# A change to a kernel

A Trainium2 kernel in raw Bass. Each change is traced through the code before it is run; then its result is given, and at the end why.

## The inputs

From the reference program:

~~~python
kernel_name = 'mk_gps_d1_gnn_r8_d618f6'
~~~

The reference program's inputs, by name, type and shape:

~~~text
x: float32 [6250, 256]
src: int32 [200000]
dst: int32 [200000]
edge_weight: float32 [200000]
L0_gnn_W_self: float32 [256, 256]
L0_gnn_W_neighbor: float32 [256, 256]
L0_gnn_bias: float32 [256]
L0_mix_w_qkv: float32 [1536, 256]
L0_mix_w_out: float32 [256, 512]
L0_mix_b_out: float32 [256]
L0_ffn_Wg: float32 [8, 256]
L0_ffn_bg: float32 [8]
L0_ffn_W1: float32 [8, 1024, 256]
L0_ffn_b1: float32 [8, 1024]
L0_ffn_W2: float32 [8, 256, 1024]
L0_ffn_b2: float32 [8, 256]
~~~

## The kernel

This version passes the check below. Parts that the changes do not touch are left out, as marked.

~~~python
import numpy as np
import concourse.bass as bass
from concourse import mybir
from contextlib import ExitStack
F32 = mybir.dt.float32
I32 = mybir.dt.int32
I16 = mybir.dt.int16
BF16 = mybir.dt.bfloat16
ALU = mybir.AluOpType
ACT = mybir.ActivationFunctionType
AX = mybir.AxisListType
P = 128
# ... lines 13 to 15 left out
D = 256
KD = D // P
EDGES = 200000
GT = 8
RING = 4
GROUPS = RING * -(-EDGES // (P * GT * RING))
ECOLS = GROUPS * GT
ROUNDS = GROUPS // RING
HEAVY = 5
WIDE = 4
WINDOWS = HEAVY * P // WIDE
PER_BLOCK = P // WIDE
PER_TURN = 4
TURNS = PER_BLOCK // PER_TURN
GROUPS_TURN = 3
GROUPS_BLOCK = GROUPS_TURN * TURNS + 2
KV_BLOCK = TURNS + 1
KV_TAIL = TILES - HEAVY * KV_BLOCK
RCOLS = TILES * WIDE
UNROLL = 3
CHUNKP = 98
CHUNKJ = ECOLS // CHUNKP
assert CHUNKP * CHUNKJ == ECOLS
LIGHT_LEAST = -(-(HEAVY * GROUPS_BLOCK + KV_TAIL + 1) // RING)
STREAM = 7
PART = 7
PARTS = TILES // PART
# ... lines 43 to 47 left out
assert ROUNDS % 2 == 1
# ... lines 49 to 117 left out
def graph_layer(nc, x, src, dst, dst_fwd, dst_rev, ew, w_self, w_nb, gnn_bias, w_q, w_kv, w_o, b_out, w_g, b_g, w_1, b_1, w_2, b_2, out):
    ctx = ExitStack()
    with ctx:
# ... lines 121 to 124 left out
        def sem(name):
            return ctx.enter_context(nc.semaphore(name))
# ... lines 127 to 129 left out
        rows = lambda t: t.rearrange("(t p) d -> p t d", p=P)
# ... lines 131 to 133 left out
        before = sb("before", [P, P])
# ... lines 135 to 140 left out
        bias = sb("bias", [P, D])
        bias2 = sb("bias2", [P, D])
# ... lines 143 to 146 left out
        r0tab = sb("r0tab", [1, 1], I32)
# ... lines 148 to 163 left out
        accs = sb("accs", [P, (TILES + 1) * D])
        since = sb("since", [P, P])
        acc = accs[:, :].rearrange("p (t d) -> p t d", d=D)
        early = Arena(big)
        srcs = early.take(ECOLS + 2 * GT, dtype=I32)
        dstf = early.take(ECOLS)
        wts = early.take(ECOLS + UNROLL)
        key = early.take(ECOLS + UNROLL)
        nlo = early.take(ECOLS + UNROLL)
        S = early.take(GT, P)
# ... lines 174 to 189 left out
        dsti = nlo[:, 0:ECOLS].bitcast(I32)
        early.at = at_G
        wn = early.take(KD, D)
# ... lines 193 to 196 left out
        rrow = early.take(3, ROUNDS)
        assert early.at <= at_A
        early.at = at_A
        dfwd = early.take(CHUNKJ * P, dtype=I32)
        drev = early.take(CHUNKJ * P, dtype=I32)
# ... lines 202 to 211 left out
        crow = ends.take(2, CHUNKP + 1)
        cscan = ends.take(2, CHUNKP + 1)
# ... lines 214 to 225 left out
        R = R_[:, :].rearrange("p (r n) -> p r n", n=RCOLS)
# ... lines 227 to 240 left out
        def wait_apart(eng, *waits):
            for w, v in waits:
                wait(eng, w, v)
            if any(not isinstance(v, int) for _, v in waits):
                eng.sem_inc(passed, 1)
        def within(v, low, high):
            return nc.s_assert_within(v, low, high, skip_runtime_bounds_check_because="it follows from the tables")
        def loaded(eng, words, *bounds):
            _, values = nc.values_load_multi_w_load_instructions(
                words, [eng.engine], min_val=0, max_val=MASK,
# ... lines 251 to 254 left out
        def groups_of(eng, g, n):
            words = loaded(eng, gtab[0:1, bass.ds(g * 2, 2 * n + 1)])
# ... lines 257 to 259 left out
        def ends_of(eng, g, n):
            words = [count(eng, v, 0, GROUPS * TILES) for v in loaded(eng, gtab[0:1, bass.ds(g * 2, n + 1, 2)])]
            return [(words[j], within(words[j + 1], 1, GROUPS * TILES)) for j in range(n)]
        def windows_of(eng, W, j0):
            words = loaded(eng, wtab[0:1, bass.ds(W * 2 + 2 * j0, PER_TURN + 3)])
            turns = WINDOWS * ECOLS
            begin = [count(eng, v, 0, turns) for v in words[0::2]]
            return [(j0 + j, begin[j], within(words[2 * j + 1], 0, ECOLS), within(begin[j + 2], 1, turns))
                    for j in range(2)]
        def chunk(eng, kk, pb, f, t):
            return within(eng.snap((kk - pb) * UNROLL + f + t), 0, ECOLS + UNROLL - 1)
# ... lines 271 to 274 left out
        def moments(step, part=slice(0, TILES)):
            me, ve, mo, vo = (st[:, part, i] for i in (1, 2, 4, 5))
            a, b, mu, v = (w[:, part] for w in (tmpa, tmpb, mean, var))
# ... lines 278 to 280 left out
            step(nc.vector.tensor_tensor(a, b, b, ALU.mult))
            step(nc.vector.tensor_scalar(b, a, 0.25, None, ALU.mult))
            step(nc.vector.tensor_tensor(a, ve, vo, ALU.add))
            step(nc.vector.scalar_tensor_tensor(out=v, in0=a, scalar=1.0 / D, in1=b, op0=ALU.mult, op1=ALU.add))
        x_in = [sem(f"x_in{c}") for c in range(7)]
        e_in, w_in, b_in, ed_in = sem("e_in"), sem("w_in"), sem("b_in"), sem("ed_in")
        k_done, k_more = sem("k_done"), sem("k_more")
        v1, v1b, v1c = sem("v1"), sem("v1b"), sem("v1c")
        stats1, std1 = sem("stats1"), sem("std1")
        rng_cols, rng_T, rng_red, rng_row = sem("rng_cols"), sem("rng_T"), sem("rng_red"), sem("rng_row")
        lo_ready, low_row = sem("lo_ready"), sem("low_row")
        xn_ready, xn_read, xT_ready = sem("xn_ready"), sem("xn_read"), sem("xT_ready")
        sup_mm, sup_ready = sem("sup_mm"), sem("sup_ready")
        xT_out = [sem(f"xT_out{s}") for s in range(DEEP)]
        sup_out = [sem(f"sup_out{s}") for s in range(DEEP)]
        reach, reach_row, reach_excl, reach_col = (sem(n) for n in ("reach", "reach_row", "reach_excl", "reach_col"))
        f_in, r_in, s_in = sem("f_in"), sem("r_in"), sem("s_in")
        bias_sum = sem("bias_sum")
# ... lines 299 to 304 stand in the diff
                    sp.wait_ge(sup_ready, t + 1)
                    sp.dma_start(support_d[t * P:(t + 1) * P, :], support[t % DEEP]).then_inc(sup_out[t % DEEP], 16)
                all_stored(sp, xT_out)
                all_stored(sp, sup_out)
                sp.wait_ge(ed_in, 16)
            @block.gpsimd
            def _(pool):
                nc.gpsimd.memset(ident[:, :], 0.0).then_inc(k_done, 1)
                nc.gpsimd.memset(before[:, :], 1.0).then_inc(k_done, 1)
                nc.gpsimd.memset(ones[:, :], 1.0).then_inc(k_done, 1)
                nc.gpsimd.memset(epsc[:, :], EPS).then_inc(k_done, 1)
                nc.gpsimd.iota(iota_i[:, :], pattern=[[1, P]], base=0, channel_multiplier=0).then_inc(k_done, 1)
                pool.wait_ge(k_done, 5)
                nc.gpsimd.affine_select(out=ident[:, :], in_=ident[:, :], compare_op=ALU.not_equal, fill=1.0,
                                        base=0, pattern=[[-1, P]], channel_multiplier=1).then_inc(k_done, 1)
                nc.gpsimd.affine_select(out=before[:, :], in_=before[:, :], compare_op=ALU.is_ge, fill=0.0,
                                        base=-1, pattern=[[1, P]], channel_multiplier=-1).then_inc(k_done, 1)
                nc.gpsimd.tensor_copy(iota[:, :], iota_i[:, :]).then_inc(k_done, 1)
                pool.wait_ge(k_done, 8)
                nc.gpsimd.tensor_scalar(iota8[:, :], iota[:, 0:E], -float(E), None, ALU.add).then_inc(k_done, 1)
                pool.wait_ge(k_done, 9)
                nc.gpsimd.iota(wfirst.bitcast(I32).rearrange("p (b j i) -> p b j i", b=HEAVY, j=TURNS),
                               pattern=[[P, HEAVY], [WIDE, TURNS], [WIDE * TURNS, PER_TURN]], base=0,
                               channel_multiplier=0).then_inc(k_more, 1)
                nc.gpsimd.iota(nodes, pattern=[[1, TILES * P]], base=0, channel_multiplier=0).then_inc(k_more, 1)
                nc.gpsimd.memset(zeros[:, :], 0.0).then_inc(k_more, 1)
                nc.gpsimd.memset(ones_b[:, :], 1.0).then_inc(k_more, 1)
                nc.gpsimd.memset(acc[:, TILES, :], 0.0).then_inc(k_more, 1)
                nc.gpsimd.tensor_scalar(since[:, :], before[:, :], -1.0, 1.0, ALU.mult, ALU.add).then_inc(k_more, 1)
                nc.gpsimd.memset(srcs[:, ECOLS:], 0).then_inc(k_more, 1)
                nc.gpsimd.memset(wts[:, ECOLS:], 0.0).then_inc(k_more, 1)
                nc.gpsimd.memset(nlo[:, ECOLS:], 0.0).then_inc(k_more, 1)
                pool.wait_ge(k_more, 9)
                nc.gpsimd.tensor_copy(wfirst, wfirst.bitcast(I32)).then_inc(k_more, 1)
                pool.wait_ge(k_more, 10)
# ... lines 340 to 371 stand in the diff
                    part = slice(PART * c, PART * (c + 1))
                    nc.scalar.activation(std[:, part], var[:, part], ACT.Sqrt, bias=epsc[:, :], scale=1.0).then_inc(std1, 1)
                def evacuate(t):
                    act.wait_ge(xn_read, t + 1)
                    wait(act, xT_out[t % DEEP], t // DEEP * 16)
                    wait(act, sup_mm, t - DEEP + 1)
                    nc.scalar.activation(flat(turned_x[t % DEEP]), psA[t % 2][:, 0:D], ACT.Copy).then_inc(xT_ready, 1)
                def take_support(t):
                    act.wait_ge(sup_mm, t + 1)
                    wait(act, sup_out[t % DEEP], t // DEEP * 16)
                    nc.scalar.activation(support[t % DEEP], psB[t % 2][:, 0:D], ACT.Copy).then_inc(sup_ready, 1)
                root(0)
                for t in range(TILES):
                    evacuate(t)
                    if t:
                        take_support(t - 1)
                    if t % PART == 4 and t // PART + 1 < PARTS:
# ... lines 389 to 391 left out
            def _(dve):
                step = Steps(dve, v1)
                dve.wait_ge(k_done, 9)
                def stats(c):
                    dve.wait_ge(x_in[c], 16)
                    for t in range(PART * c, PART * (c + 1)):
                        nc.vector.bn_stats(st[:, t, :], acc[:, t, :]).then_inc(v1b, 1)
                    dve.wait_ge(v1b, PART * (c + 1))
                    moments(step, slice(PART * c, PART * (c + 1)))
                    dve.sem_inc(stats1, 1)
                def norms(first, end):
                    for t in range(first, end):
                        if t % PART == 0:
                            part = slice(t, t + PART)
                            dve.wait_ge(std1, t // PART + 1)
                            step(nc.vector.reciprocal(rstd[:, part], std[:, part]))
                        wait(dve, xn_read, t - DEEP + 1)
                        nc.vector.tensor_scalar(xn[:, t % DEEP, :], acc[:, t, :], mean[:, t:t + 1], rstd[:, t:t + 1],
                                                ALU.subtract, ALU.mult).then_inc(xn_ready, 1)
# ... lines 411 to 413 left out
                dve.wait_ge(e_in, 16)
                blk_i = key[:, 0:ECOLS].bitcast(I32)
                step(nc.vector.tensor_scalar(blk_i, dsti, 7, None, ALU.arith_shift_right))
                step(nc.vector.tensor_copy(key[:, 0:ECOLS], blk_i))
                step(nc.vector.tensor_copy(dstf, dsti))
# ... lines 419 to 426 left out
                step(nc.vector.scalar_tensor_tensor(out=key[:, 0:ECOLS], in0=key[:, 0:ECOLS], scalar=float((TILES - 1) * P),
                                                    in1=dstf, op0=ALU.mult, op1=ALU.add))
                step(nc.vector.tensor_scalar(dsti, dsti, P - 1, None, ALU.bitwise_and))
# ... lines 430 to 447 left out
                step(nc.vector.tensor_scalar(rall[:, 0:1], rall[:, 0:1], float(ROUNDS - LIGHT_LEAST), None, ALU.min))
                step(nc.vector.tensor_copy(r0tab[0:1, :], rall[:, 0:1]))
# ... lines 450 to 471 left out
                dve.wait_ge(f_in, 16)
                by_chunk = lambda v: v[0:CHUNKP, :].rearrange("p (j e) -> p j e", e=P)
                low = lambda v: v[0:CHUNKP, :]
                step(nc.vector.tensor_reduce(low(cmax), by_chunk(dfwd), AX.X, ALU.max))
                norms(28, 32)
                stats(5)
                dve.wait_ge(r_in, 16)
                step(nc.vector.tensor_reduce(low(cmin), by_chunk(drev), AX.X, ALU.min))
# ... lines 480 to 483 left out
                all_keys, all_lo, all_src = key[:, 0:ECOLS], nlo[:, 0:ECOLS], srcs[:, 0:ECOLS]
                by_group = dstf.rearrange("p (g t) -> p g t", t=GT)
                low_lanes = psC[1][:, 0:GROUPS].unsqueeze(2).to_broadcast([P, GROUPS, GT])
# ... lines 487 to 492 left out
                step(nc.vector.scalar_tensor_tensor(out=dstf.bitcast(I32), in0=dstf.bitcast(I32), scalar=-P, in1=dsti,
# ... lines 494 to 497 left out
                for i, (op, start) in enumerate(((ALU.max, -1.0), (ALU.min, float(NODES)))):
                    row = crow[0:1, i, 0:CHUNKP]
                    step(nc.vector.tensor_copy(row, psE[0:1, i * CHUNKP:(i + 1) * CHUNKP]))
# ... lines 501 to 504 left out
                dve.wait_ge(s_in, 16)
# ... lines 506 to 511 left out
                step(nc.vector.memset(key[:, ECOLS:], -1.0))
                dve.wait_ge(reach_col, 1)
                step(nc.vector.tensor_copy(low(carry), psE[0:CHUNKP, 0:2]))
# ... lines 515 to 517 left out
            def _(pe):
                pe.wait_ge(k_done, 9)
                pe.wait_ge(w_in, 16)
                def turn(t):
                    pe.wait_ge(xn_ready, t + 1)
# ... lines 523 to 527 left out
                def product(t):
                    pe.wait_ge(xT_ready, t + 1)
                    wait(pe, sup_ready, t - 1)
                    for k in range(KD):
                        last = nc.tensor.matmul(psB[t % 2][:, 0:D], turned_x[t % DEEP][:, k, :], wn[:, k, :],
                                                start=(k == 0), stop=(k == KD - 1))
                    last.then_inc(sup_mm, 1)
                def turns(first, end):
                    for t in range(first, end):
# ... lines 537 to 556 left out
                for i, v in enumerate((pmax, pmin)):
                    last = nc.tensor.matmul(psE[0:1, i * CHUNKP:(i + 1) * CHUNKP], v[0:CHUNKP, CHUNKJ - 1:CHUNKJ],
                                            ident[0:CHUNKP, 0:CHUNKP], start=True, stop=True)
                last.then_inc(reach_row, 1)
                turns(35, TILES)
                product(TILES - 1)
                pe.wait_ge(reach_excl, 1)
                for i in range(2):
                    last = nc.tensor.matmul(psE[0:CHUNKP, i:i + 1], cscan[0:1, i, 0:CHUNKP], ident[0:1, 0:1],
                                            start=True, stop=True)
                last.then_inc(reach_col, 1)
        m_in, g_in = sem("m_in"), sem("g_in")
        xl_in = [sem(f"xl_in{s}") for s in range(PART)]
        kw_in, xk_in = sem("kw_in"), sem("xk_in")
        idx_ready = sem("idx_ready")
        gathered = [sem(f"gathered{s}") for s in range(RING)]
        landed, group_used = sem("landed"), sem("group_used")
        v2, v2k, s_ready, s_used, ps_free = (sem(n) for n in (
# ... lines 575 to 580 stand in the diff
        evicted, applied, apply_added = (sem(n) for n in ("evicted", "applied", "apply_added"))
        summed = [sem(f"summed{s}") for s in range(2)]
        sup_in = [sem(f"sup_in{s}") for s in range(STREAM)]
        sup_used = sem("sup_used")
        part = [p[:, 0:RCOLS] for p in (psD, psE)]
        mark = [p[:, RCOLS:RCOLS + 1] for p in (psD, psE)]
        whole = psC[1][:, 0:D]
        halves = [range(0, 25), range(25, TILES)]
        with nc.Block() as block:
            @block.sync
            def _(sp):
                sp.dma_start(wkv, w_kv.rearrange("(k p) d -> p k d", p=P)).then_inc(kw_in, 16)
                sp.dma_start(wg[:, :, :], w_g.rearrange("(k p) e -> p k e", p=P)).then_inc(g_in, 16)
                sp.dma_start(bg[:, :], b_g.partition_broadcast(P)).then_inc(g_in, 16)
                sp.dma_start(b1T[:, :], b_1).then_inc(g_in, 16)
                def load_x(kt):
                    sp.wait_ge(kv_mm, kt + 1)
                    sp.dma_start(flat(xk), xnT_d[bass.ds(kt, 1), :, :].rearrange("a p d -> (a p) d")).then_inc(xk_in, 16)
                with sp.Fori(0, HEAVY) as b:
                    with sp.Fori(0, KV_BLOCK) as j:
                        load_x(b * KV_BLOCK + j)
                    with sp.Fori(0, TILES // STREAM) as h:
                        for s in range(STREAM):
                            sp.wait_ge(sup_used, b * TILES + h * STREAM + s + 1)
                            sp.dma_start(sup_s[s],
                                         support_d[bass.ds(h * (STREAM * P) + s * P, P), :]).then_inc(sup_in[s], 16)
                with sp.Fori(HEAVY * KV_BLOCK, TILES) as kt:
                    load_x(kt)
# ... lines 609 to 619 left out
            def _(pool):
                r0 = pool.value_load(r0tab[0:1, 0:1], min_val=0, max_val=ROUNDS - LIGHT_LEAST)
                HALF = RING * GT // 2
                def take_sources(r, h):
                    nc.gpsimd.tensor_copy(idxs[:, h * HALF:(h + 1) * HALF],
                                          srcs[:, bass.ds(r * (RING * GT) + h * HALF, HALF)]).then_inc(idx_ready, 1)
# ... lines 626 to 628 left out
                def gather_round(i, later):
                    for s in range(RING):
                        if s == 1:
                            take_sources(within(pool.snap(r0 + i), 0, ROUNDS - 1), 1)
                        if s == 3:
                            take_sources(within(pool.snap(r0 + i + 1), 0, ROUNDS), 0)
# ... lines 635 to 637 left out
                        for t in range(GT):
                            nc.gpsimd.indirect_dma_start(
                                out=G[:, s, t, :], out_offset=None, in_=support_d,
                                in_offset=bass.IndirectOffsetOnAxis(ap=idxs[:, s * GT + t:s * GT + t + 1], axis=0),
# ... lines 642 to 646 left out
                take_sources(r0, 0)
                gather_round(0, False)
                rounds = within(pool.snap(pool.snap(ROUNDS - r0) & MASK), LIGHT_LEAST, ROUNDS)
# ... lines 650 to 653 left out
            def _(act):
                act.wait_ge(tables, 1)
                def select_source(j, pb, f, end):
                    s = j % 2
                    with act.Fori(pb, end) as kk:
                        for t in range(UNROLL):
                            c = chunk(act, kk, pb, f, t)
                            act.wait_ge(l_ready[s], kk * UNROLL + t + 1)
                            nc.scalar.activation(apart[s][:, t, :], iota[:, :], ACT.Abs, bias=nlo[:, bass.ds(c, 1)],
                                                 scale=1.0).then_inc(abs_ready[s], 1)
                        for t in range(UNROLL):
# ... lines 665 to 667 left out
                            nc.scalar.activation(L[:, s * UNROLL + t, :], apart[s][:, t, :], ACT.Relu, bias=ones[:, 0:1],
                                                 scale=-1.0).then_inc(l_ready[s], 1)
                def evict(b, j, W, place):
# ... lines 671 to 673 left out
                    at = within(act.snap(place * WIDE + j * (TURNS * WIDE)), 0, P - WIDE)
                    nc.scalar.activation(A[:, :, bass.ds(at, WIDE)], part[j % 2].rearrange("p (h d) -> p h d", d=WIDE),
# ... lines 676 to 682 left out
                def root(kt):
                    wait_apart(act, (v2k, kt * 2 + 2))
                    nc.scalar.activation(kvs[:, 1, :], kvs[:, 0, :], ACT.Sqrt, bias=epsc[:, :],
                                         scale=1.0 / DH).then_inc(kv_std, 1)
                with act.Fori(0, HEAVY) as b:
                    with act.Fori(0, TURNS) as j:
                        W = b * PER_BLOCK + j * PER_TURN
                        kt = b * KV_BLOCK + j
                        two = windows_of(act, W, 0)
                        select_source(*two[0])
                        select_source(*two[1])
                        square(kt)
                        evict(b, 0, W, j)
                        two = windows_of(act, W, 2)
                        select_source(*two[0])
                        evict(b, 1, W, j)
                        root(kt)
                        select_source(*two[1])
                        evict(b, 2, W, j)
                        evict(b, 3, W, j)
                    square(b * KV_BLOCK + TURNS)
                    root(b * KV_BLOCK + TURNS)
                with act.Fori(HEAVY * KV_BLOCK, TILES) as kt:
# ... lines 706 to 708 left out
            def _(dve):
                step = Steps(dve, v2)
                dve.sem_inc(s_used, GT)
                for free in (s_ready, ps_free, kvn_ready, apply_added):
                    dve.sem_inc(free, 1)
                for s in range(2):
                    dve.sem_inc(l_ready[s], UNROLL)
                    dve.sem_inc(lr_used[s], UNROLL)
                low = lambda v: v[0:CHUNKP, :]
                all_keys = key[:, 0:ECOLS]
                shape = [CHUNKP, CHUNKJ, WINDOWS]
                at_window = lambda v: low(v).unsqueeze(1).to_broadcast(shape)
                at_chunk = lambda v: low(v).unsqueeze(2).to_broadcast(shape)
                step(nc.vector.tensor_tensor(below[0:CHUNKP], at_window(wfirst), at_chunk(pmax), ALU.is_gt))
                step(nc.vector.tensor_tensor(above[0:CHUNKP], at_chunk(pmin), at_window(wfirst), ALU.is_ge))
                dve.sem_inc(counts, 1)
                dve.wait_ge(kw_in, 16)
                for k in range(KD):
                    w = per_head(wkv[:, k, :])
                    step(nc.vector.tensor_reduce(wmean[:, k, :], w, AX.X, ALU.add))
                    step(nc.vector.tensor_scalar(wmean[:, k, :], wmean[:, k, :], 1.0 / DH, None, ALU.mult))
                    step(nc.vector.tensor_tensor(w, w, wmean[:, k, :].unsqueeze(2).to_broadcast([P, 2 * HEADS, DH]),
                                                 ALU.subtract))
# ... lines 732 to 737 stand in the diff
                step(nc.vector.memset(zero, 0.0))
                step(nc.vector.tensor_copy(f, psD[0:1, 0:WINDOWS]))
                step(nc.vector.scalar_tensor_tensor(out=c, in0=psE[0:1, 0:WINDOWS], scalar=-1.0, in1=f,
                                                    op0=ALU.mult, op1=ALU.subtract))
                step(nc.vector.tensor_scalar(c, c, float(ECOLS), 1.0, ALU.add, ALU.max))
                step(nc.vector.tensor_scalar(c, c, float(UNROLL - 1), 683.0, ALU.add, ALU.mult))
                step(nc.vector.tensor_copy(tmp.bitcast(I32), c))
                step(nc.vector.tensor_scalar(tmp.bitcast(I32), tmp.bitcast(I32), 11, None, ALU.arith_shift_right))
                step(nc.vector.tensor_copy(turns, tmp.bitcast(I32)))
                by_word = wtab[0:1, :].rearrange("p (w c) -> p w c", c=2)
                for s in range(2):
                    mine = turns[:, s::2]
                    step(nc.vector.tensor_tensor_scan(scan[:, s::2], zero[:, s::2], mine, 0.0, ALU.add, ALU.add))
                step(nc.vector.memset(wtab[0:1, 0:2], 0))
                step(nc.vector.memset(wtab[0:1, 2:4], 0))
                step(nc.vector.tensor_copy(by_word[:, 2:, 0], scan))
                step(nc.vector.memset(by_word[:, WINDOWS:, 1], 0))
                step(nc.vector.tensor_copy(by_word[:, 0:WINDOWS, 1], f))
# ... lines 756 to 762 stand in the diff
                    b = within(dve.snap(dve.snap(low_before) >> 7), 0, TILES - 1)
                    q = bass.ds(within(dve.snap(dve.snap(low_before) & (P - 1)), 0, P - 1), 1)
                    total = psBB[:, within(dve.snap(n1 & 1), 0, 1), 0:D]
                    dve.wait_ge(ps_free, n1)
                    nc.vector.scalar_tensor_tensor(out=acc[:, b, :], in0=total, scalar=since[:, q], in1=acc[:, b, :],
                                                   op0=ALU.mult, op1=ALU.add)
                    nc.vector.scalar_tensor_tensor(out=acc[:, b + 1, :], in0=total, scalar=before[:, q], in1=acc[:, b + 1, :],
                                                   op0=ALU.mult, op1=ALU.add).then_inc(ps_free, 1)
                def groups_from(i, n):
                    g = within(dve.snap(r0 * RING + i), 0, GROUPS - n)
                    return [(within(dve.snap(g + j), 0, GROUPS - 1), *rest) for j, rest in enumerate(groups_of(dve, g, n))]
                def select_node(g, first, low0, end):
                    with dve.Fori(first, end) as n:
                        b = within(dve.snap(n - first), 0, TILES - 1)
                        dve.wait_ge(s_ready, n * GT + 1)
                        for t in range(GT):
                            c = bass.ds(g * GT + t, 1)
                            dve.wait_ge(s_used, n * GT + t + 1)
                            nc.vector.tensor_scalar(S[:, t, :], nodes[:, bass.ds(b * P, P)], dstf[:, c], wts[:, c],
                                                    ALU.is_equal, ALU.mult).then_inc(s_ready, 1)
                        add_sum(n + 1)
                        dve.reg_mov(low_before, within(dve.snap(b * P + low0), 0, NODES - 1))
                def select_place(place, j, pb, f, end):
                    s = j % 2
                    at = within(dve.snap(place * WIDE + j * (TURNS * WIDE)), 0, P - WIDE)
                    places = nodes.rearrange("p (h d) -> p h d", d=P)[:, :, bass.ds(at, WIDE)]
                    with dve.Fori(pb, end) as kk:
                        for t in range(UNROLL):
                            c = bass.ds(chunk(dve, kk, pb, f, t), 1)
                            dve.wait_ge(lr_used[s], kk * UNROLL + t + 1)
                            nc.vector.tensor_scalar(R[:, s * UNROLL + t, :].rearrange("p (h d) -> p h d", d=WIDE),
                                                    places, key[:, c], wts[:, c],
                                                    ALU.is_equal, ALU.mult).then_inc(r_ready[s], 1)
# ... lines 796 to 801 stand in the diff
                    wait_apart(dve,
                               (v2k, kt * 2 + 3),
                               (dots_mm, kt + 1))
                    for c in range(2):
                        nc.vector.tensor_tensor(
                            per_head(kvn[:, c * INNER:(c + 1) * INNER]), per_head(psA[c][:, :]),
                            kvs[:, 2, c * HEADS:(c + 1) * HEADS].unsqueeze(2).to_broadcast([P, HEADS, DH]),
                            ALU.mult).then_inc(kvn_ready, 1)
                with dve.Fori(0, HEAVY) as b:
                    with dve.Fori(0, TURNS) as j:
                        kt = b * KV_BLOCK + j
                        W = b * PER_BLOCK + j * PER_TURN
                        three = groups_from(b * GROUPS_BLOCK + j * GROUPS_TURN, GROUPS_TURN)
                        select_node(*three[0])
                        two = windows_of(dve, W, 0)
                        select_place(j, *two[0])
                        select_place(j, *two[1])
                        head_sums(kt)
                        select_node(*three[1])
                        two = windows_of(dve, W, 2)
                        select_place(j, *two[0])
                        select_place(j, *two[1])
                        normalise(kt)
                        select_node(*three[2])
                    two = groups_from(b * GROUPS_BLOCK + TURNS * GROUPS_TURN, 2)
                    select_node(*two[0])
                    head_sums(b * KV_BLOCK + TURNS)
                    normalise(b * KV_BLOCK + TURNS)
                    nc.vector.tensor_scalar(all_keys, all_keys, -float(NKEY), None, ALU.add).then_inc(v2, 1)
                    select_node(*two[1])
                    dve.wait_ge(applied, b + 2)
                    nc.vector.tensor_tensor(acc[:, b, :], acc[:, b, :], whole, ALU.add).then_inc(apply_added, 1)
                    dve.wait_ge(v2, b + (step.n + 1))
                with dve.Fori(HEAVY * KV_BLOCK, TILES) as kt:
                    one = groups_from(kt + HEAVY * (GROUPS_BLOCK - KV_BLOCK), 1)
                    select_node(*one[0])
                    head_sums(kt)
                    normalise(kt)
                with dve.Fori(HEAVY * GROUPS_BLOCK + KV_TAIL, within(dve.snap((ROUNDS - r0) * RING), LIGHT_LEAST * RING, GROUPS)) as i:
                    one = groups_from(i, 1)
                    select_node(*one[0])
                pairs = dve.value_load(gtab[0:1, 2 * GROUPS:2 * GROUPS + 1], min_val=1, max_val=GROUPS * TILES)
                dve.wait_ge(s_used, pairs * GT + GT)
                add_sum(pairs + 1)
                dve.wait_ge(dots_mm, TILES + 1)
                nc.vector.tensor_copy(flat(dots), psC[0][:, :]).then_inc(v2, 1)
                dve.wait_ge(v2, step.n + HEAVY + 1)
            @block.tensor
            def _(pe):
                pe.sem_inc(kv_mm, 1)
                pe.sem_inc(applied, 1)
# ... lines 853 to 858 stand in the diff
                        last = nc.tensor.matmul(out_[0:1, 0:WINDOWS], ones_b[0:CHUNKP, 0:1], v[0:CHUNKP, j, :],
                                                start=(j == 0), stop=(j == CHUNKJ - 1))
                last.then_inc(counts_row, 1)
# ... lines 862 to 868 stand in the diff
                def sum_group(i, first, end):
                    wait_apart(pe, (landed, i + 1))
                    slot = within(pe.snap(i & (RING - 1)), 0, RING - 1)
                    with pe.Fori(first, end) as n:
                        pe.wait_ge(ps_free, n + 1)
                        bank = within(pe.snap(n & 1), 0, 1)
                        for t in range(GT):
                            pe.wait_ge(s_ready, n * GT + t + 2)
                            nc.tensor.matmul(psBB[:, bank, 0:D], S[:, t, :],
                                             G[:, bass.ds(slot, 1), t, :].rearrange("p a d -> p (a d)"),
                                             start=(t == 0), stop=(t == GT - 1)).then_inc(s_used, 1)
                    used_mark = psBB[:, within(pe.snap(end & 1), 0, 1), D:D + 1]
                    pe.wait_ge(ps_free, end + 1)
                    nc.tensor.matmul(used_mark[0:1, :], zeros[:, 0:1], zeros[:, 0:1], start=True, stop=True).then_inc(group_used, 1)
                def sum_window(W, j, pb, f, end):
                    s = j % 2
                    pe.wait_ge(evicted, W + j + 1)
                    nc.tensor.matmul(mark[s], zeros[:, :], zeros[:, 0:1], start=True, stop=False)
                    with pe.Fori(pb, end) as kk:
                        for t in range(UNROLL):
# ... lines 889 to 891 left out
                            nc.tensor.matmul(part[s], L[:, s * UNROLL + t, :], R[:, s * UNROLL + t, :],
# ... lines 893 to 903 left out
                def add_dots(kt, stop=False):
                    pe.wait_ge(kvn_ready, kt * 2 + 3)
                    for h in range(PAIRS):
                        cols = slice(h * P, (h + 1) * P)
# ... lines 908 to 914 left out
                with pe.Fori(0, HEAVY) as b:
                    with pe.Fori(0, TURNS) as j:
                        W = b * PER_BLOCK + j * PER_TURN
                        kt = b * KV_BLOCK + j
                        three = groups_from(b * GROUPS_BLOCK + j * GROUPS_TURN, GROUPS_TURN)
                        keys_values(kt)
                        sum_group(*three[0])
                        two = windows_of(pe, W, 0)
                        sum_window(W, *two[0])
                        sum_window(W, *two[1])
                        sum_group(*three[1])
                        two = windows_of(pe, W, 2)
                        sum_window(W, *two[0])
                        sum_window(W, *two[1])
                        add_dots(kt)
                        sum_group(*three[2])
                    two = groups_from(b * GROUPS_BLOCK + TURNS * GROUPS_TURN, 2)
                    keys_values(b * KV_BLOCK + TURNS)
# ... lines 933 to 937 left out
                    sum_group(*two[0])
# ... lines 939 to 942 left out
                    add_dots(b * KV_BLOCK + TURNS)
                    sum_group(*two[1])
                with pe.Fori(HEAVY * KV_BLOCK, TILES - 1) as kt:
                    one = groups_from(kt + HEAVY * (GROUPS_BLOCK - KV_BLOCK), 1)
                    keys_values(kt)
                    sum_group(*one[0])
                    add_dots(kt)
                one = groups_from(HEAVY * GROUPS_BLOCK + KV_TAIL - 1, 1)
                keys_values(TILES - 1)
                sum_group(*one[0])
                add_dots(TILES - 1, True)
                with pe.Fori(HEAVY * GROUPS_BLOCK + KV_TAIL, within(pe.snap((ROUNDS - r0) * RING), LIGHT_LEAST * RING, GROUPS)) as i:
                    one = groups_from(i, 1)
                    sum_group(*one[0])
# ... lines 957 to 989 left out
        with nc.Block() as block:
            @block.sync
            def _(sp):
# ... lines 993 to 998 left out
                def store_x1(c):
                    sp.wait_ge(x1_add, PART * (c + 1))
                    sp.dma_start(rows(out[0:ROWS, :])[:, PART * c:PART * (c + 1), :],
                                 acc[:, PART * c:PART * (c + 1), :]).then_inc(x1_out, 16)
# ... lines 1003 to 1014 left out
                sp.dma_start(b2, b_2.partition_broadcast(P)).then_inc(b2_in, 16)
# ... lines 1016 to 1040 left out
            def _(act):
                def root(c):
                    act.wait_ge(stats3, c + 1)
                    part = slice(PART * c, PART * (c + 1))
                    nc.scalar.activation(std[:, part], var[:, part], ACT.Sqrt, bias=epsc[:, :], scale=1.0).then_inc(std3, 1)
# ... lines 1046 to 1049 left out
                for t in range(PART + 1, TILES + LAG):
                    if t % PART == 1 and t // PART <= PARTS:
# ... lines 1052 to 1067 left out
            def _(dve):
# ... lines 1069 to 1082 left out
                def add(t):
                    dve.wait_ge(x1_mm, t + 1)
                    nc.vector.tensor_tensor(acc[:, t, :], acc[:, t, :], psC[t % 2][:, 0:D], ALU.add).then_inc(x1_add, 1)
                def stats(t):
                    dve.wait_ge(x1_add, t + 1)
                    nc.vector.bn_stats(st[:, t, :], acc[:, t, :]).then_inc(v3b, 1)
                def invert(c):
                    part = slice(PART * c, PART * (c + 1))
                    dve.wait_ge(std3, c + 1)
                    step(nc.vector.reciprocal(rstd[:, part], std[:, part]))
                def norm(t):
                    wait(dve, turned, t - RING3 + 1)
                    wait(dve, xn2_out[t % RING3], t // RING3 * 16)
                    nc.vector.tensor_scalar(xn3[t % RING3], acc[:, t, :], mean[:, t:t + 1], rstd[:, t:t + 1],
                                            ALU.subtract, ALU.mult).then_inc(xn3_ready, 1)
                for t in range(TILES + LAG):
# ... lines 1099 to 1107 left out
                    if c >= 0 and t % PART == 0 and c < PARTS:
                        dve.wait_ge(v3b, PART * (c + 1))
                        moments(step, slice(PART * c, PART * (c + 1)))
# ... lines 1111 to 1115 left out
                def by_expert(v):
                    return v.unsqueeze(1).to_broadcast([P, *TE])
                def by_tile(v):
                    return v.unsqueeze(2).to_broadcast([P, *TE])
                step(nc.vector.tensor_tensor(lg, psE[:, 0:TILES * E].rearrange("p (t e) -> p t e", e=E),
                                             by_expert(bg[:, :]), ALU.add))
                for scores, m, one in ((lg, m1, one1), (lg2, m2, one2)):
# ... lines 1123 to 1126 left out
                    step(nc.vector.tensor_tensor(one, by_expert(iota8[:, :]), by_tile(i1), ALU.is_equal))
                    if one is one1:
# ... lines 1129 to 1160 left out
                for k, one in enumerate((one1, one2)):
                    step(nc.vector.tensor_tensor(cand, one, slot, ALU.mult))
# ... lines 1163 to 1179 left out
                for i in range(INVS):
                    q = slice(i * INV, (i + 1) * INV)
# ... lines 1182 to 1185 left out
                    nc.vector.tensor_tensor(h, iota[:, 0:SLOT_TILES].unsqueeze(1).to_broadcast([P, INV, SLOT_TILES]),
                                            flat(hi)[:, q].unsqueeze(2).to_broadcast([P, INV, SLOT_TILES]),
                                            ALU.is_equal).then_inc(inv_ready, 1)
                    nc.vector.tensor_tensor(inv_L[:, i % 2, :].rearrange("p (q n) -> p q n", q=INV),
                                            iota[:, :].unsqueeze(1).to_broadcast([P, INV, P]),
                                            flat(lo)[:, q].unsqueeze(2).to_broadcast([P, INV, P]),
                                            ALU.is_equal).then_inc(inv_L_ready, 1)
                    dve.wait_ge(inv_ready, 2 * i + 1)
                    nc.vector.tensor_tensor(inv_R[:, i % 2, :].rearrange("p (q n) -> p q n", q=INV)[:, :, 0:SLOT_TILES], h,
                                            flat(tok1)[:, q].unsqueeze(2).to_broadcast([P, INV, SLOT_TILES]),
# ... lines 1196 to 1207 left out
            def _(pe):
# ... lines 1209 to 1254 left out
                for i in range(INVS):
# ... lines 1256 to 1258 left out
                    for q in range(INV):
                        ends = dict(start=(i == q == 0), stop=(i == INVS - 1 and q == INV - 1))
                        lhs = inv_L[:, i % 2, q * P:(q + 1) * P]
                        cols = slice(2 * q * SLOT_TILES, 2 * (q + 1) * SLOT_TILES)
# ... lines 1263 to 1280 left out
        def over_slots(eng, head, both, tail):
            m = eng.value_load(ttab[0:1, 0:1], min_val=LEAST_TILES // 2 - 1, max_val=SLOT_TILES // 2 - 1)
# ... lines 1283 to 1290 left out
        with nc.Block() as block:
            @block.gpsimd
            def _(pool):
                def gather(t, s, n):
                    nc.gpsimd.tensor_copy(gidx[:, s:s + 1], slot_tok[:, bass.ds(t, 1)]).then_inc(gidx_ready, 1)
                    wait_apart(pool, (gidx_ready, n))
                    nc.gpsimd.indirect_dma_start(
                        out=xs[:, s, :], out_offset=None, in_=xn2_d,
                        in_offset=bass.IndirectOffsetOnAxis(ap=gidx[:, s:s + 1], axis=0)).then_inc(xs_in[s], 16)
                def scatter(b):
                    nc.gpsimd.tensor_copy(sidx[:, b.s:b.s + 1], slot_out[:, bass.ds(b.t, 1)]).then_inc(sidx_ready, 1)
# ... lines 1302 to 1305 left out
                    nc.gpsimd.indirect_dma_start(
                        out=out, out_offset=bass.IndirectOffsetOnAxis(ap=sidx[:, b.s:b.s + 1], axis=0),
# ... lines 1308 to 1329 left out
            def _(act):
# ... lines 1331 to 1337 left out
                def relu(c):
                    e = act.value_load(ttab[0:1, bass.ds(c.t + 1, 1)], min_val=0, max_val=E - 1)
# ... lines 1340 to 1342 left out
                    for j in range(HJ):
                        nc.scalar.activation(hT[:, c.s, j, :], hidden[c.s][j // 4][:, (j % 4) * P:(j % 4 + 1) * P],
                                             ACT.Relu, bias=b1T[:, bass.ds(e * HJ + j, 1)]).then_inc(hT_ready, 1)
# ... lines 1346 to 1355 left out
            def _(dve):
                dve.sem_inc(y_ready, 2)
                def take_w1(t, s):
                    e = dve.value_load(ttab[0:1, bass.ds(t + 1, 1)], min_val=0, max_val=E - 1)
                    wait_apart(dve, (g1_done, t + 1))
                    nc.vector.tensor_copy(flat(w1s[:, s, :, :]), wts_e[:, bass.ds(e, 1), 0:KD * H].rearrange("p a n -> p (a n)")).then_inc(w1s_ready, 1)
                def take_y(b):
                    e = dve.value_load(ttab[0:1, bass.ds(b.t + 1, 1)], min_val=0, max_val=E - 1)
                    nc.vector.tensor_scalar(b2p[:, b.s, :], b2[:, bass.ds(e, 1), :].rearrange("p a d -> p (a d)"),
                                            slot_p[:, bass.ds(b.t, 1)], None, ALU.mult).then_inc(b2p_ready, 1)
# ... lines 1366 to 1368 left out
                    nc.vector.scalar_tensor_tensor(
                        out=y[:, b.s, :], in0=(psD, psE)[b.s][:, 0:D], scalar=slot_p[:, bass.ds(b.t, 1)],
# ... lines 1371 to 1380 left out
            def _(pe):
# ... lines 1382 to 1399 left out
                def second(b):
                    e = pe.value_load(ttab[0:1, bass.ds(b.t + 1, 1)], min_val=0, max_val=E - 1)
                    pe.wait_ge(hT_ready, b.t * HJ + 3 * HJ)
                    pe.wait_ge(y_ready, b.t + 1)
                    for j in range(HJ):
                        last = nc.tensor.matmul((psD, psE)[b.s][:, 0:D], hT[:, b.s, j, :],
                                                wts_e[:, bass.ds(e, 1), KD * H + j * D:KD * H + (j + 1) * D].rearrange("p a d -> p (a d)"),
# ... lines 1407 to 1418 left out
def kernel(**a):
# ... lines 1420 to 1425 left out
    def edge_cols(v):
        return np.ascontiguousarray(v.reshape(ECOLS, P).T)
    wqkv = np_("L0_mix_w_qkv")
    arrays = {
        "x": padded(np_("x"), ROWS),
        "src": edge_cols(padded(np_("src"), ECOLS * P)),
        "dst": edge_cols(padded(np_("dst"), ECOLS * P, NODES - 1)),
        "dst_fwd": padded(np_("dst"), ECOLS * P, NODES - 1).reshape(CHUNKP, CHUNKJ * P),
        "dst_rev": np.ascontiguousarray(padded(np_("dst"), ECOLS * P, NODES - 1)[::-1]).reshape(CHUNKP, CHUNKJ * P),
        "ew": edge_cols(padded(np_("edge_weight"), ECOLS * P)),
        "w_self": np_("L0_gnn_W_self"),
        "w_nb": np_("L0_gnn_W_neighbor"),
        "gnn_bias": np_("L0_gnn_bias"),
# ... lines 1439 to 1441 left out
        "b_out": np_("L0_mix_b_out"),
# ... lines 1443 to 1455 left out
~~~

## The check

Each version is built for the chip and then run in the instruction-level simulator with its race detector on. The run must end, and the outputs must be finite and agree with the reference within bounds. A version can fail by a data race, a semaphore race, a deadlock, NaN or inf, wrong values, a read of memory that it has not written, or a refusal by the build. The simulator fills memory that was never written with NaN and refuses most reads of bytes that still belong to an earlier tile.

## Change 1, to the kernel above

~~~diff
--- before.py
+++ after.py
@@ -299,6 +299,11 @@
         with nc.Block() as block:
             @block.sync
             def _(sp):
+                for c in range(2):
+                    sp.dma_start(acc[:, PART * c:PART * (c + 1), :],
+                                 rows(x)[:, PART * c:PART * (c + 1), :]).then_inc(x_in[c], 16)
+                sp.dma_start(dsti, dst).then_inc(e_in, 16)
+                sp.dma_start(wn, w_nb.rearrange("(k p) d -> p k d", p=P)).then_inc(w_in, 16)
                 for t in range(TILES):
                     sp.wait_ge(xT_ready, t + 1)
                     sp.dma_start(xnT_d[t, :, :], flat(turned_x[t % DEEP])).then_inc(xT_out[t % DEEP], 16)
@@ -340,32 +345,20 @@
                 nc.gpsimd.iota(grow[0:1, 7, :].bitcast(I32), pattern=[[1, GROUPS]], base=0, channel_multiplier=0).then_inc(k_more, 1)
                 pool.wait_ge(k_more, 11)
                 nc.gpsimd.tensor_copy(grow[0:1, 7, :], grow[0:1, 7, :].bitcast(I32)).then_inc(k_more, 1)
+                for c in range(2, PARTS):
+                    pool.dma_start(acc[:, PART * c:PART * (c + 1), :],
+                                   rows(x)[:, PART * c:PART * (c + 1), :]).then_inc(x_in[c], 16)
+                pool.dma_start(dfwd[0:CHUNKP, :], dst_fwd).then_inc(f_in, 16)
+                pool.dma_start(drev[0:CHUNKP, :], dst_rev).then_inc(r_in, 16)
+                pool.dma_start(srcs[:, 0:ECOLS], src).then_inc(s_in, 16)
+                pool.dma_start(wts[:, 0:ECOLS], ew).then_inc(ed_in, 16)
+                pool.dma_start(bias[:, :], gnn_bias.partition_broadcast(P)).then_inc(b_in, 16)
+                pool.dma_start(bias2[:, :], b_out.partition_broadcast(P)).then_inc(b_in, 16)
                 pool.wait_ge(b_in, 32)
                 nc.gpsimd.tensor_tensor(bias[:, :], bias[:, :], bias2[:, :], ALU.add).then_inc(bias_sum, 1)
                 pool.wait_ge(bias_sum, 1)
-                for c in range(PARTS):
-                    pool.wait_ge(xn_ready, PART * (c + 1))
-                    part = slice(PART * c, PART * (c + 1))
-                    nc.gpsimd.tensor_tensor(acc[:, part, :], acc[:, part, :],
-                                            bias[:, :].unsqueeze(1).to_broadcast([P, PART, D]), ALU.add).then_inc(bias_sum, 1)
-                pool.wait_ge(bias_sum, PARTS + 1)
             @block.scalar
             def _(act):
-                def load_x(c):
-                    act.dma_start(acc[:, PART * c:PART * (c + 1), :],
-                                  rows(x)[:, PART * c:PART * (c + 1), :]).then_inc(x_in[c], 16)
-                load_x(0)
-                load_x(1)
-                act.dma_start(dsti, dst).then_inc(e_in, 16)
-                act.dma_start(wn, w_nb.rearrange("(k p) d -> p k d", p=P)).then_inc(w_in, 16)
-                for c in range(2, PARTS):
-                    load_x(c)
-                act.dma_start(bias[:, :], gnn_bias.partition_broadcast(P)).then_inc(b_in, 16)
-                act.dma_start(bias2[:, :], b_out.partition_broadcast(P)).then_inc(b_in, 16)
-                act.dma_start(dfwd[0:CHUNKP, :], dst_fwd).then_inc(f_in, 16)
-                act.dma_start(drev[0:CHUNKP, :], dst_rev).then_inc(r_in, 16)
-                act.dma_start(srcs[:, 0:ECOLS], src).then_inc(s_in, 16)
-                act.dma_start(wts[:, 0:ECOLS], ew).then_inc(ed_in, 16)
                 act.wait_ge(k_done, 9)
                 def root(c):
                     act.wait_ge(stats1, c + 1)
@@ -575,6 +568,7 @@
             "v2", "v2k", "s_ready", "s_used", "ps_free"))
         kv_w, kv_mm, kv_sq, kv_std, kvn_ready, dots_mm = (sem(n) for n in (
             "kv_w", "kv_mm", "kv_sq", "kv_std", "kvn_ready", "dots_mm"))
+        biased = sem("biased")
         counts, counts_row, tables = (sem(n) for n in ("counts", "counts_row", "tables"))
         abs_ready, l_ready, r_ready, lr_used = ([sem(f"{n}{s}") for s in range(2)] for n in (
             "abs_ready", "l_ready", "r_ready", "lr_used"))
@@ -732,6 +726,7 @@
                 step(nc.vector.memset(S[:, 0:PAIRS, :], 0.0))
                 step(nc.vector.memset(psBB[:, 1, 0:D], 0.0))
                 dve.sem_inc(v2k, 1)
+                r0 = dve.value_load(r0tab[0:1, 0:1], min_val=0, max_val=ROUNDS - LIGHT_LEAST)
                 dve.wait_ge(counts_row, 1)
                 f, c, turns, scan, tmp = (wrow[0:1, i, :] for i in range(5))
                 zero = nil[0:1, :]
@@ -756,7 +751,6 @@
                 dve.sem_inc(tables, 1)
                 dve.sem_inc(kv_w, 1)
                 dve.wait_ge(dots_mm, 1)
-                r0 = dve.value_load(r0tab[0:1, 0:1], min_val=0, max_val=ROUNDS - LIGHT_LEAST)
                 low_before = dve.alloc_register("low_before")
                 dve.reg_mov(low_before, HEAVY * P)
                 def add_sum(n1):
@@ -796,6 +790,9 @@
                 def head_sums(kt):
                     dve.wait_ge(kv_sq, kt * 2 + 2)
                     nc.vector.tensor_reduce(kvs[:, 0, :], per_head(sq), AX.X, ALU.add).then_inc(v2k, 1)
+                    mine = acc[:, bass.ds(kt, 1), :].rearrange("p a d -> p (a d)")
+                    nc.vector.tensor_tensor(mine, mine, bias[:, :], ALU.add).then_inc(biased, 1)
+                    dve.wait_ge(biased, kt + 1)
                 def normalise(kt):
                     dve.wait_ge(kv_std, kt + 1)
                     nc.vector.reciprocal(kvs[:, 2, :], kvs[:, 1, :]).then_inc(v2k, 1)
@@ -853,6 +850,7 @@
                 pe.sem_inc(sup_used, STREAM)
                 pe.sem_inc(evicted, 2)
                 pe.sem_inc(group_used, RING)
+                r0 = pe.value_load(r0tab[0:1, 0:1], min_val=0, max_val=ROUNDS - LIGHT_LEAST)
                 pe.wait_ge(counts, 1)
                 for out_, v in ((psD, below), (psE, above)):
                     for j in range(CHUNKJ):
@@ -862,7 +860,6 @@
                 pe.wait_ge(kv_w, 1)
                 blank = S[:, 0:PAIRS, :].rearrange("p t q -> p (t q)")
                 nc.tensor.matmul(psC[0][:, :], ident[:, :], blank, start=True, stop=False).then_inc(dots_mm, 1)
-                r0 = pe.value_load(r0tab[0:1, 0:1], min_val=0, max_val=ROUNDS - LIGHT_LEAST)
                 def groups_from(i, n):
                     g = within(pe.snap(r0 * RING + i), 0, GROUPS - n)
                     return [(pe.snap(i + j), *rest) for j, rest in enumerate(ends_of(pe, g, n))]
~~~

### Trace

1. The hunks, in order.
 - Block 1 `sync` gains DMAs for `acc` parts 0 and 1 (`x_in[0..1]`), `dsti` (`e_in`) and `wn` (`w_in`).
 - Block 1 `gpsimd` gains DMAs for `acc` parts 2 to 6, `dfwd`, `drev`, `srcs`, `wts`, `bias` and `bias2`, and loses the seven adds of `bias` into `acc`. `scalar` loses all its loads.
 - A new semaphore `biased` appears.
 - In block 2, DVE and PE read `r0` earlier.
 - `head_sums(kt)` gains `acc[kt] += bias` on DVE, `.then_inc(biased, 1)` and a wait for `biased >= kt + 1`.

2. Does each moved load keep its count? Each `x_in[c]` gets 16 once. `e_in`, `w_in`, `f_in`, `r_in`, `s_in` and `ed_in` get 16 each, and `b_in` gets 32 from two DMAs. The waits are `x_in[c]` 16, `e_in` 16, `w_in` 16, `f_in` 16, `r_in` 16, `s_in` 16, `ed_in` 16 and `b_in` 32. Waiting for the full 32 from two DMAs means both have landed. Every count agrees.

3. Can the later issue on Pool deadlock? Pool's printed waits before the loads are `k_done` 5, 8, 9 and `k_more` 9, 10, 11. All of these are raised by Pool's own instructions. SP issues its four loads before its first wait, `xT_ready`. DVE's `stats(0)` needs only `x_in[0]`. No cycle forms. DVE may hold the shared port while descriptors are written, which costs only time.

4. Do the Pool loads collide with Pool's memsets? `srcs[:, ECOLS:]` and `wts[:, ECOLS:]` are the tails, and the DMAs write `0:ECOLS`. `dsti` views `nlo[:, 0:ECOLS]`, and the memset takes `nlo[:, ECOLS:]`. The memsets are also waited for by `k_more` 9 before Pool issues. The ranges are disjoint. None of these DMAs casts on a queue where casting is forbidden: the two moved to SP carry the same operands as they did on ACT.

5. Is `bias` complete in block 2? `pool.wait_ge(bias_sum, 1)` follows the sum of `bias` and `bias2`, and the block ends after it. No printed line rewrites `bias`. The first read in `head_sums(0)` finds the sum.

6. Is `r0` ready at its earlier read? `r0tab` is written in block 1 by a `step`, and block 2 starts afterwards. DVE defines `r0` before `groups_from` and before the loop bounds. PE does too. This closes.

7. Is each tile biased exactly once? The heavy loop has `HEAVY` = 5 trips. `TURNS` = 32 / 4 = 8, so `KV_BLOCK` = 9, and the kt values run 0 to 7 plus 8, then 9 to 17, and so on to 44. With 49 tiles the tail gives 45 to 48. `biased` is 1 after kt 0, 18 after kt 17 and 49 after kt 48. The wait `kt + 1` is met by the instruction just issued, so it cannot hang. The value also matches, since addition order changes only rounding. `norms` used the unbiased `acc` in block 1, as before.

8. Is the new instruction legal? It has two SBUF inputs and one SBUF output, all starting at partition 0, of shape `[P, D]` float32. That is fine for VectorE.

9. What else touches `acc` in block 2? `add_sum` on DVE reads and writes `acc[b]` and `acc[b + 1]`. The heavy add writes `acc[:, b, :]` for b = 0 to 4. After the new add, `dve.wait_ge(biased, kt + 1)` orders it before all later ones. The heavy add for block b follows in the same queue behind that wait. The direction "new add first" is closed.

10. What of the other direction, the last `add_sum` before the new add? The last `add_sum` signals `ps_free`. The new add reads `acc[kt]` after `dve.wait_ge(kv_sq, kt * 2 + 2)` and a `tensor_reduce`. No printed line there waits for `ps_free`. The Trainium skill's Vector page states that a same-engine read after write is not made safe by the drain and wants a semaphore. It also measured that one intervening DVE op removes the stale read on silicon, but that is no ordering edge for a detector. The kernel's own style agrees: `dve.wait_ge(ps_free, n1)` inside `add_sum` waits for the previous `add_sum`, although eight `tensor_scalar` instructions stand between. The PSUM data is already covered by the `s_used` waits up to `n * GT + 8`, so that wait serves DVE's own accumulation.

11. Does another chain supply the edge? `kv_sq` comes from ACT's `square(kt)`, which follows PE's `keys_values(kt)`. In the kt = 8b + b + 8 position PE issues `keys_values` before `sum_group(*two[0])`. PE's wait `ps_free >= end + 1` sits inside that later `sum_group`, so it cannot precede this kv product. In the inner turns two windows stand between. `select_place` has three credits in `lr_used[s]`, so a one-trip window waits only for the previous use of its slots. Only a window of two or more trips would carry an edge through PE. At the end-of-block position there is no window at all: `select_node(*two[0])` is followed directly by `head_sums(b * KV_BLOCK + TURNS)`. The omitted lines of `square` and `keys_values` are not visible, but PE's order makes an edge unlikely.

12. Do the addresses meet? There are 196 groups of 1024 edges. If dst is nearly sorted and evenly spread, one tile takes about four groups, and light work starts near tile 5 (`low_before` = `HEAVY * P`). For b = 1 at the end position, kt = 17, and 26 + 24 + 1 = 51 groups have been selected. The tile reached is about 5 + 51 / 4, near 17. `add_sum` then writes `acc[17]` and `acc[18]`, and the new add reads and writes `acc[17]`. With an uneven spread the crossing moves, yet kt runs 0 to 48 while the light tile moves from 5 upward more slowly, so they cross somewhere. The inner turns near there have windows of four nodes, about one or two columns, hence one trip under `UNROLL` = 3, with no edge either.

13. Weighing. Loads, counts, coverage and bounds all hold. The remaining fault is the unordered pair, `add_sum`'s write of `acc[b]` or `acc[b + 1]` against the new `acc[kt] += bias`, which lacks a `ps_free` wait. Values would probably still be right in engine order, so a detector report should come first. The doubt lies in the unseen lines, in the dst distribution and in how strictly the same engine is treated. A data race is the forecast.

Verdict before the run: it fails with a data race (chance of passing: 42 in 100).

### Result

The version failed with a data race.

~~~text
RaceCondition: Single-core race (core 0)
READ(accs) without proper synchronization with prior op WRITE(accs) which is DVE instruction #809, but this READ is only synchronized with DVE instructions through #800.
Prior Instruction I-3681 : DVE TensorScalarPtr out=[dt.float32@accs_set:R[DVE_tmp_3679][[12800, 128], [1, 256]]] in=[dt.float32@psBB_set:R[DVE_tmp_3688][[1024, 128], [1, 256]], dt.float32@since_set:R[DVE_tmp_3694][[128, 128], [1, 1]], dt.float32@accs_set:R[DVE_tmp_3679][[12800, 128], [1, 256]]] op0=AluOpType.mult reverse0=False op1=AluOpType.add reverse1=False apply_transpose=False is_tensor_scalar_addr=False is_scalar_tensor_tensor=True is_tensor_tensor_scan=False negate_second_output=False 
Current Instruction I-3724 : DVE TensorTensor out=[dt.float32@accs_set:R[DVE_tmp_3729][[12800, 128], [1, 256]]] in=[dt.float32@accs_set:R[DVE_tmp_3729][[12800, 128], [1, 256]], dt.float32@bias_set:[[256, 128], [1, 256]]] op=AluOpType.add  update:S[biased]++1
~~~

## Trying a fix

Steps 10 and 12 found it: I-3681 (#809) is `add_sum`'s `since` write, I-3724 the `biased` add, ordered only through #800. The add needs `ps_free` at `end + 1` of the group just selected, at all three `head_sums` calls; this spares every `add_sum` an extra wait.

~~~diff
--- before.py
+++ after.py
@@ -788,7 +788,8 @@
                                                     places, key[:, c], wts[:, c],
                                                     ALU.is_equal, ALU.mult).then_inc(r_ready[s], 1)
-                def head_sums(kt):
+                def head_sums(kt, end):
                     dve.wait_ge(kv_sq, kt * 2 + 2)
                     nc.vector.tensor_reduce(kvs[:, 0, :], per_head(sq), AX.X, ALU.add).then_inc(v2k, 1)
+                    dve.wait_ge(ps_free, end + 1)
                     mine = acc[:, bass.ds(kt, 1), :].rearrange("p a d -> p (a d)")
                     nc.vector.tensor_tensor(mine, mine, bias[:, :], ALU.add).then_inc(biased, 1)
@@ -814,5 +815,5 @@
                         select_place(j, *two[0])
                         select_place(j, *two[1])
-                        head_sums(kt)
+                        head_sums(kt, three[0][-1])
                         select_node(*three[1])
                         two = windows_of(dve, W, 2)
@@ -823,5 +824,5 @@
                     two = groups_from(b * GROUPS_BLOCK + TURNS * GROUPS_TURN, 2)
                     select_node(*two[0])
-                    head_sums(b * KV_BLOCK + TURNS)
+                    head_sums(b * KV_BLOCK + TURNS, two[0][-1])
                     normalise(b * KV_BLOCK + TURNS)
                     nc.vector.tensor_scalar(all_keys, all_keys, -float(NKEY), None, ALU.add).then_inc(v2, 1)
@@ -833,5 +834,5 @@
                     one = groups_from(kt + HEAVY * (GROUPS_BLOCK - KV_BLOCK), 1)
                     select_node(*one[0])
-                    head_sums(kt)
+                    head_sums(kt, one[0][-1])
                     normalise(kt)
                 with dve.Fori(HEAVY * GROUPS_BLOCK + KV_TAIL, within(dve.snap((ROUNDS - r0) * RING), LIGHT_LEAST * RING, GROUPS)) as i:
~~~

`ps_free` starts at 1 and the last `add_sum(end)` raises it to `end + 1`, after both of its writes. PE already waits for that value after each group, and DVE has issued the increment before the new wait, so no deadlock arises. The existing `biased` wait covers the other direction. The remaining risks are the left-out helper that yields `end`, register pressure, and a fault that this race hid; a pass is likely. Chance of passing: 87 in 100.

The patched version passed the check.

The run confirms that waiting for `ps_free` at `end + 1` before the `biased` add ends the report, and no further fault showed; the patched version was not run on a chip. It cures the fault, adding a real edge at all three calls and keeping every part of the change. It gives up only overlap of that add with an unfinished `add_sum`. No run tested the three calls one by one.

## Why change 1 failed

The deciding rule is from the message and the Trainium skill's Vector page: same-engine program order does not synchronise a read after a write. Before the change, Pool added `bias` in the earlier block and waited for `bias_sum` at `PARTS + 1`, so no `add_sum` could be in flight.

On silicon a `tensor_reduce` always stands between, and the page measured that one intervening DVE op removes the stale read, so probably only the checker objects; this pattern itself was not run there.

The trace in hindsight. Step 10 decided it, naming the missing `ps_free` wait and the same-engine rule; step 11 showed that the end-of-block call has no window to supply an edge.

Step 4 is false: "the two moved to SP". Four DMAs moved: `acc` parts 0 and 1, `dsti` and `wn`.

Step 11 left out the tail loop, where `select_node(*one[0])` is also followed directly by `head_sums(kt)`, and it rested on unseen lines of `square` and `keys_values`. Step 12's crossing near tile 17 and its one-trip windows assume an even `dst`, a guess.

The first run settles that the accesses meet and that the checker demands the edge within DVE, but not which turn met it. The patched version's pass shows that the `ps_free` wait supplies the edge and that no second fault was hidden from the check.

To carry over. When a read-modify-write of a shared accumulator is moved onto the engine that already updates it, check that the last earlier update that may overlap is ordered before it, by a wait that covers that update, by an explicit drain or by a chain of waits through another engine, and not only that later updates wait for the new instruction.
